# A change to a kernel

A Trainium2 kernel in raw Bass. Each change is traced through the code before it is run; then its result is given, and at the end why.

## The inputs

The reference program's inputs, by name, type and shape:

~~~text
L0_attn_x: float32 [16, 256, 128]
L0_attn_Wq: float32 [128, 128]
L0_attn_Wk: float32 [128, 128]
L0_attn_Wv: float32 [128, 128]
L0_attn_Wp: float32 [128, 128]
L0_attn_bp: float32 [128]
L0_attn_conv_w: float32 [128, 3]
L0_attn_conv_b: float32 [128]
L0_ffn_router_w: float32 [128, 8]
L0_ffn_router_b: float32 [8]
L0_ffn_gate_w: float32 [8, 128, 344]
L0_ffn_up_w: float32 [8, 128, 344]
L0_ffn_down_w: float32 [8, 344, 128]
L0_ffn_sh_gate_w: float32 [128, 344]
L0_ffn_sh_up_w: float32 [128, 344]
L0_ffn_sh_down_w: float32 [344, 128]
~~~

## The kernel

This version passes the check below. Parts that the changes do not touch are left out, as marked.

~~~python
from contextlib import ExitStack
import numpy as np
import concourse.bass as bass
from concourse import mybir
F32 = mybir.dt.float32
F32R = mybir.dt.float32r
I32 = mybir.dt.int32
ALU = mybir.AluOpType
ACT = mybir.ActivationFunctionType
AX = mybir.AxisListType
P = 128
BY_ACT = [0, 1, 4, 5]
NORM_VAR = [3, 11]
class Turn:
    def __init__(self, n, k, r, least):
        self.n, self.k, self.r, self.least = n, k, r, least
    def past(self, depth):
        if isinstance(self.n, int):
            return self.n >= depth
        assert self.least >= depth
        return True
def pipeline(eng, total, lag, ring, step, after={}, loop=True, peeled=1, first=0):
    def at(s, r, k, least):
        def turn(d):
            if isinstance(s, int):
                n = s - d
                return Turn(n, n % ring, n // ring, n) if 0 <= n < total else None
            return Turn(s - d, (k - d) % ring, r + (k - d) // ring, least - d)
        return turn
    def alone(steps):
        for s in steps:
            step(at(s, 0, s % ring, s))
            if s in after:
                after[s]()
    alone(range(first, peeled * ring if loop else total))
    if loop:
        with eng.Fori(peeled, total // ring) as r:
            for k in range(ring):
                step(at(r * ring + k, r, k, peeled * ring + k))
    alone(range(total, total + lag))
def first_turn(d):
    return Turn(0, 0, 0, 0) if d == 0 else None
class Chain:
    def __init__(self, eng, sem, start=0, hold=None):
        self.eng, self.sem, self.n, self.hold = eng, sem, start, hold
    def link(self, ins):
        self.n = self.n + 1
        ins.then_inc(self.sem, 1)
        self.eng.wait_ge(self.sem, self.n)
        if self.hold is not None:
            self.eng.sem_inc(self.hold, 1)
def build(nc, x, wqT, wkvT, wpT, bp, conv_w, conv_b, router_w, router_b,
          gate_w, up_w, down_w, sh_gate_w, sh_up_w, sh_down_w, out, slots, pair_out):
    B, S, D = x.shape
    NT = B * S // P
    G = 4
    NG = NT // G
    GT = G * P
    BG = GT // S
    TB = S // P
    HEADS = 16
    HD = D // HEADS
    E, _, F = gate_w.shape
    FC = [P, P, F - 2 * P]
    NC = len(FC)
    TILES = NT * 2 + E
    REC = D + 4
    LOW, ROW, HIGH = slice(0, 2 + D), slice(2, 2 + D), slice(2, REC)
    GU = 2 * F
    WCOLS = 2 * GU + NC * 2 * P
    TOK = NT * P
    EPS = 1e-5
    assert D == P and len(FC) == 3 and 0 < FC[2] <= P and TILES % 8 == 0
    with ExitStack() as ctx:
        def sb(name, shape, dt=F32):
            return ctx.enter_context(nc.sbuf_tensor(name, shape, dt))
        def sem(name):
            return ctx.enter_context(nc.semaphore(name))
# ... lines 79 to 81 left out
        W = sb("W", [P, E + 1, WCOLS], F32R)
        stage = sb("stage", [P, 2, GU + NC * P])
        split = sb("split", [P, 8192], F32R)
        split_x = sb("split_x", [P, 4, D], F32R)
# ... lines 86 to 89 left out
        before = sb("before", [P, P])
# ... lines 91 to 99 left out
        pad = sb("pad", [P, REC])
        slot_id = sb("slot_id", [P, TILES])
        same_expert = sb("same_expert", [P, E, NT])
        expert_id = sb("expert_id", [P, E])
        expert_id_up = sb("expert_id_up", [P, E])
        tile_ends = sb("tile_ends", [P, 2, TILES])
        tile_expert = sb("tile_expert", [P, TILES], I32)
        slot_lo = sb("slot_lo", [P, NT], I32)
        slot_hi = sb("slot_hi", [P, NT], I32)
        tile_no = sb("tile_no", [P, TILES])
        mv = sb("mv", [P, NT, 2])
        small = sb("small", [P, 14, NT])
# ... lines 112 to 116 left out
        def area(base):
            at = [0]
            def take(*shape):
                n = int(np.prod(shape))
                v = base[:, at[0]:at[0] + n]
                at[0] += n
                if len(shape) == 2:
                    return v.rearrange("p (a b) -> p a b", a=shape[0])
                return v
            return take
        take = area(work)
        xr = take(2, GT)
# ... lines 129 to 139 left out
        L = take(NT, E)
# ... lines 141 to 146 left out
        chosen = take(NT, E)
        first = take(NT, E)
        pos = first
        totals = second.rearrange("p t e -> p (t e)").rearrange("p (e t) -> p e t", e=E)
        stats = work[:, routing_at:routing_at + NT * 6].rearrange("p (t s) -> p t s", s=6)
# ... lines 152 to 155 left out
        FP = NC * P
# ... lines 157 to 161 left out
        take = area(split)
        xh_s = take(2, GT)
        xl_s = take(2, GT)
        hh_s = take(2 * NC, GT)
        hl_s = take(2 * NC, GT)
# ... lines 167 to 169 left out
        hl_e = take(2, FP)
        def w_gu(e, part, which):
            a = part * GU + which * F
            return W[:, e, a:a + F]
        def w_down(e):
            return W[:, e, 2 * GU:WCOLS].rearrange("p (c w) -> p c w", c=NC)
        PS = ctx.enter_context(nc.psum_tensor("PS", [P, 8, 512], F32))
        y_psum = PS[:, 6:8, :].rearrange("p b (t w) -> p (b t) w", w=2 * P)
        kv_psum = PS[:, 1:3, :].rearrange("p b (t w) -> p (b t) w", w=2 * D)
        consts_in = sem("consts_in")
        x_in = [sem(f"x_in{j}") for j in range(NG)]
        pool_const = sem("pool_const")
        masks_ready = sem("masks_ready")
# ... lines 183 to 187 left out
        w_high_act = sem("w_high_act")
        w_split = sem("w_split")
        ln_step = sem("ln_step")
        std_ready = sem("std_ready")
# ... lines 192 to 201 left out
        counts_mm = sem("counts_mm")
        counts_read = sem("counts_read")
        routed = sem("routed")
        tiles_ready = sem("tiles_ready")
        spread = sem("spread")
        xr_in = [sem(f"xr_in{j}") for j in range(2)]
# ... lines 208 to 215 left out
        state_mm = sem("state_mm")
        kvm_ready = sem("kvm_ready")
        num_mm = sem("num_mm")
        num_step = sem("num_step")
# ... lines 220 to 228 left out
        sh_xl = sem("sh_xl")
        sh_gu_mm = sem("sh_gu_mm")
        sh_silu = sem("sh_silu")
        sh_h = sem("sh_h")
# ... lines 233 to 238 left out
        h_clear = sem("h_clear")
# ... lines 240 to 266 left out
        N_CONST = 8
        CLEARS = 9
        @block.sync
        def _(sp):
            for g in range(NG):
                sp.dma_start(acc[:, G * g:G * g + G, :], x_rows[:, G * g:G * g + G, :]).then_inc(x_in[g], 16)
            def load_weights(gate, up, down, k):
                sp.dma_start(stage[:, k, 0:F], gate).then_inc(stage_in[k], 16)
                sp.dma_start(stage[:, k, F:GU], up).then_inc(stage_in[k], 16)
                d = stage[:, k, GU:].rearrange("p (c w) -> p c w", c=NC)
                sp.dma_start(d[:, 0:2, :], down[0:2 * P, :].rearrange("(c p) w -> p c w", p=P)).then_inc(stage_in[k], 16)
                sp.dma_start(d[0:FC[2], 2, :], down[2 * P:F, :]).then_inc(stage_in[k], 16)
            sp.wait_ge(stage_clear, 1)
            load_weights(sh_gate_w, sh_up_w, sh_down_w, 0)
            load_weights(gate_w[0], up_w[0], down_w[0], 1)
            sp.wait_ge(pad_ready, 1)
            def clear_slots(i):
                n = TILES // CLEARS
                sp.dma_start(slot_rows[:, i * n:(i + 1) * n, :],
                             pad[:, :].unsqueeze(1).to_broadcast([P, n, REC])).then_inc(slots_cleared, 16)
            EARLY = CLEARS - (E - 2)
            for i in range(EARLY):
                clear_slots(i)
            for e in range(1, E):
                sp.wait_ge(w_split, e)
                load_weights(gate_w[e], up_w[e], down_w[e], (e + 1) % 2)
                if e >= 2:
                    clear_slots(EARLY + e - 2)
            sp.wait_ge(w_split, E + 1)
            sp.wait_ge(spread, 16 * 2 * NT)
            def xs_load(turn):
                t = turn(0)
                if t.past(2):
                    sp.wait_ge(ex_xT_mm, 4 * t.n - 4)
                    sp.sem_inc(sp_loads, 1)
                    sp.wait_ge(meta_ready, t.n - 1)
                    sp.sem_inc(sp_loads, 1)
                sp.dma_start(xs[:, 4 * t.k:4 * t.k + 4, :],
                             slot_rows[:, bass.ds(t.n * 4, 4), :]).then_inc(xs_in[t.k], 16)
            pipeline(sp, TILES // 4, 0, 2, xs_load)
            for j in range(4):
                sp.wait_ge(y_sent[j], 16 * TILES // 4)
            pair = pair_out.rearrange("(t p) d -> p t d", p=P)
            Q = NT // 4
            for j in range(4):
                sp.dma_start(xT[:, j * Q * P:(j + 1) * Q * P].rearrange("p (t d) -> p t d", d=D),
                             pair[:, j * Q:(j + 1) * Q, :]).then_inc(pair_in[j], 16)
                sp.dma_start(rec[:, j * Q:(j + 1) * Q, ROW],
                             pair[:, NT + j * Q:NT + (j + 1) * Q, :]).then_inc(pair_in[j], 16)
            for j in range(4):
                sp.wait_ge(fin_ready, j + 1)
                sp.dma_start(out_rows[:, j * Q:(j + 1) * Q, :], acc[:, j * Q:(j + 1) * Q, :]).then_inc(stored, 16)
            sp.wait_ge(stored, 64)
        @block.gpsimd
        def _(pool):
            c = Chain(pool, pool_const)
            pool.memset(stage[:, :, GU + 2 * P:], 0.0).then_inc(stage_clear, 1)
            c.link(pool.memset(ident[:, :], 0.0))
            c.link(pool.affine_select(out=ident[:, :], in_=ident[:, :], compare_op=ALU.not_equal, fill=1.0,
# ... lines 326 to 342 left out
            pool.memset(same_expert[:, :, 0:1], 0.0)
            exact = {"allow_small_or_imprecise_dtypes": True}
            pool.iota(expert_id[:, :], [[1, E]], base=0, channel_multiplier=0, **exact)
            pool.iota(expert_id_up[:, :], [[1, E]], base=E, channel_multiplier=0, **exact)
            pool.iota(tile_no[:, :], [[1, TILES]], base=0, channel_multiplier=0, **exact)
            pool.iota(slot_id[:, :], [[P, TILES]], base=0, channel_multiplier=1, **exact)
            pool.memset(vb[:, :, D:D + 1], 1.0)
            pool.iota(rec[:, :, 0], [[P, NT]], base=-TOK, channel_multiplier=1, **exact)
            pool.iota(rec[:, :, REC - 2], [[P, NT]], base=0, channel_multiplier=1, **exact).then_inc(masks_ready, 1)
            by_pool = 0
            for n in range(E + 1):
                if n == 4:
                    pool.wait_ge(consts_in, 16 * N_CONST)
                    pool.wait_ge(xn_ready, NG)
                    pool.tensor_tensor(acc[:, :, :], acc[:, :, :], bpb[:, :].unsqueeze(1).to_broadcast([P, NT, D]),
                                       ALU.add).then_inc(bias_added, 1)
                k, e = n % 2, (n - 1) % (E + 1)
                pool.wait_ge(stage_in[k], 64 * (n // 2 + 1))
                d, d_in = w_down(e), stage[:, k, GU:].rearrange("p (c w) -> p c w", c=NC)
                if n in BY_ACT:
                    pool.wait_ge(w_high_act, BY_ACT.index(n) + 1)
                else:
                    pool.tensor_copy(W[:, e, 0:GU], stage[:, k, 0:GU])
                    pool.tensor_copy(d[:, :, 0:P], d_in).then_inc(w_high, 1)
                    by_pool += 1
                    pool.wait_ge(w_high, by_pool)
                pool.tensor_tensor(W[:, e, GU:2 * GU], stage[:, k, 0:GU], W[:, e, 0:GU].bitcast(F32), ALU.subtract)
                pool.tensor_tensor(d[:, :, P:2 * P], d_in, d[:, :, 0:P].bitcast(F32), ALU.subtract).then_inc(w_split, 1)
            pool.wait_ge(routed, 1)
            pool.wait_ge(slots_cleared, 16 * CLEARS)
# ... lines 373 to 379 left out
            for e in range(E - 1):
                c.link(pool.tensor_scalar(ended, tile_no[:, :], cols[:, 1, e:e + 1], None, ALU.is_ge))
                c.link(pool.tensor_tensor(count, count, ended, ALU.add))
            pool.tensor_copy(tile_expert[:, :], count).then_inc(tiles_ready, 1)
            def slot_data(t):
                pool.wait_ge(xs_in[t.k], 16 * (t.r + 1))
# ... lines 386 to 399 left out
            def send_step(turn):
# ... lines 401 to 404 left out
                for j in range(4):
                    if ahead and j == 2:
                        slot_data(ahead)
                    if t:
# ... lines 409 to 411 left out
                        pool.indirect_dma_start(out=pair_out,
                                                out_offset=bass.IndirectOffsetOnAxis(ap=dest[:, k:k + 1], axis=0),
                                                in_=y_buf[:, j, :], in_offset=None).then_inc(y_sent[j], 16)
            pipeline(pool, TILES // 4, 1, 2, send_step)
        @block.tensor
        def _(pe):
            pe.wait_ge(masks_ready, 1)
            pe.wait_ge(consts_in, 16 * N_CONST)
            def norm_step(turn):
                if t := turn(0):
# ... lines 422 to 424 left out
                    for j in range(G):
                        m = nc.tensor.transpose(PS[:, t.k, j * P:(j + 1) * P], rec[:, t.n * G + j, ROW], ident[:, :])
                    m.then_inc(xT_mm, 1)
                if t := turn(1):
                    pe.wait_ge(xT_out, t.n + 1)
                    for j in range(t.n * G, t.n * G + G):
                        m = nc.tensor.matmul(PS[:, 4, j * E:(j + 1) * E], xT[:, j * P:(j + 1) * P], router_sb[:, :],
                                             start=True, stop=True)
                    m.then_inc(logits_mm, 1)
            pipeline(pe, NG, 1, 2, norm_step, loop=False)
            def count_tokens():
                pe.wait_ge(chosen_ready, 1)
                m = chosen.rearrange("p t e -> p (t e)")
                nc.tensor.matmul(PS[:, 6, 0:NT * E], before[:, :], m, start=True, stop=True)
                nc.tensor.matmul(PS[:, 6, NT * E:2 * NT * E], ones[:, :], m, start=True, stop=True).then_inc(counts_mm, 1)
            def attention_step(turn):
                if t := turn(0):
                    pe.wait_ge(xr_in[t.k], 16 * (t.r + 1))
                    if t.past(1):
                        pe.wait_ge(q_ready, t.n)
                    nc.tensor.matmul(PS[:, 0, :], wq_sb[:, :], xr[:, t.k, :], start=True, stop=True).then_inc(q_mm, 1)
                if t := turn(1):
                    pe.wait_ge(k_ready, t.n + 1)
                    pe.wait_ge(v_act, t.n + 1)
                    if t.past(1):
                        pe.wait_ge(kvm_ready, t.n)
                    for j in range(G):
                        b, i = j // TB, j % TB
                        m = nc.tensor.matmul(PS[:, 3, b * (D + 1):(b + 1) * (D + 1)], kb[:, t.k * G + j, :],
                                             vb[:, t.k * G + j, :], start=(i == 0), stop=(i == TB - 1))
                    m.then_inc(state_mm, 1)
                if t := turn(0):
                    for j in range(G):
                        m = nc.tensor.matmul(PS[:, 1 + j // 2, (j % 2) * 2 * D:(j % 2 + 1) * 2 * D],
                                             xr[:, t.k, j * P:(j + 1) * P], wkv_sb[:, :], start=True, stop=True)
                    m.then_inc(kv_mm, 1)
                if t := turn(2):
                    pe.wait_ge(attn_ready, t.n + 1)
                    if t.past(1):
                        pe.wait_ge(at_ready, t.n)
                    for j in range(G):
                        m = nc.tensor.transpose(PS[:, 6, j * P:(j + 1) * P], attn[:, j, :], ident[:, :])
                    m.then_inc(atT_mm, 1)
                if t := turn(1):
                    pe.wait_ge(kvm_ready, t.n + 1)
                    pe.wait_ge(q_ready, t.n + 1)
                    if t.past(1):
                        pe.wait_ge(attn_ready, t.n)
                    for j in range(G):
                        w = D + HEADS
                        m = nc.tensor.matmul(PS[:, 4 + j // 2, (j % 2) * w:(j % 2 + 1) * w],
                                             qT[:, t.k, j * P:(j + 1) * P], kvm[:, t.k * BG + j // TB, :],
                                             start=True, stop=True)
                    m.then_inc(num_mm, 1)
                if t := turn(2):
                    pe.wait_ge(at_ready, t.n + 1)
                    if t.past(1):
                        pe.wait_ge(proj_added, t.n)
                    for j in range(G):
                        m = nc.tensor.matmul(PS[:, 7, j * D:(j + 1) * D], atT[:, t.k, j * P:(j + 1) * P], wp_sb[:, :],
                                             start=True, stop=True)
                    m.then_inc(proj_mm, 1)
            pipeline(pe, NG, 2, 2, attention_step, peeled=2,
                     after={0: count_tokens, 1: lambda: pe.wait_ge(counts_read, 1)})
            pe.wait_ge(w_split, 1)
            def products(out_ap, left, right):
                (lh, ll), (rh, rl) = left, right
                nc.tensor.matmul(out_ap, lh, rh, start=True, stop=False)
                nc.tensor.matmul(out_ap, lh, rl, start=False, stop=False)
                return nc.tensor.matmul(out_ap, ll, rh, start=False, stop=True)
            def shared_step(turn):
                if gu := turn(1):
                    pe.wait_ge(sh_xl, gu.n + 1)
                    for c in range(NC):
                        if gu.past(1):
                            pe.wait_ge(sh_h, (gu.n - 1) * NC + c + 1)
                        for which in range(2):
                            a = which * F + c * P
                            m = products(PS[0:FC[c], NC * which + c, :],
                                         (W[:, E, a:a + FC[c]], W[:, E, GU + a:GU + a + FC[c]]),
                                         (xh_s[:, gu.k, :], xl_s[:, gu.k, :]))
                        m.then_inc(sh_gu_mm, 1)
                if y := turn(2):
                    pe.wait_ge(sh_hl, y.n * NC + NC)
                    if y.past(1):
                        pe.wait_ge(sh_added, y.n)
                    for j in range(G):
                        m = down(PS[:, 6 + j // 2, (j % 2) * 2 * P:(j % 2 + 1) * 2 * P], w_down(E),
                                 lambda c, h, j=j: (hh_s, hl_s)[h][0:FC[c], y.k * NC + c, j * P:(j + 1) * P])
                    m.then_inc(sh_y_mm, 1)
            def down(out_ap, wd, hidden):
                for c in range(NC):
                    nc.tensor.matmul(out_ap, hidden(c, 0), wd[0:FC[c], c, :], start=(c == 0), stop=False)
                    m = nc.tensor.matmul(out_ap[:, 0:D], hidden(c, 1), wd[0:FC[c], c, 0:P],
                                         start=False, stop=(c == NC - 1))
                return m
            pipeline(pe, NG, 2, 2, shared_step, peeled=2)
            pe.wait_ge(tiles_ready, 1)
            pe.wait_ge(w_split, E + 1)
            pe.wait_ge(h_clear, 1)
            def experts_of(first):
                return list(nc.values_load_multi_w_load_instructions(
                    tile_expert[0:1, bass.ds(first, 4)], engines=(mybir.EngineType.PE,), min_val=0, max_val=E - 1,
                    skip_runtime_bounds_check_because="a count of seven comparisons")[1])
            known = {}
            def expert_step(turn):
                if t := turn(1):
                    if t.k == 7:
                        known.update(enumerate(experts_of(t.n - 3), 4))
                    if t.k % 4 == 0:
                        known.update(enumerate(experts_of(t.n), t.k))
                if t := turn(0):
                    pe.wait_ge(xs_in[t.k // 4], 16 * (t.r + 1))
                    if t.past(1):
                        pe.wait_ge(ex_xl, t.n)
                    nc.tensor.transpose(PS[:, 4, 0:P], xs[:, t.k, ROW],
                                        ident[:, :]).then_inc(ex_xT_mm, 1)
                if t := turn(1):
                    w = W[:, bass.ds(known[t.k], 1), 0:2 * GU].rearrange("p e w -> p (e w)")
                    pe.wait_ge(ex_xl, t.n + 1)
                    if t.past(2):
                        pe.wait_ge(ex_h, t.n - 1)
                    p = t.k % 2
                    g, u = PS[:, p, 0:F], PS[:, 2 + p, 0:F]
                    nc.tensor.matmul(g, xh_e[:, p, :], w[:, 0:F], start=True, stop=False)
                    nc.tensor.matmul(g, xh_e[:, p, :], w[:, GU:GU + F], start=False, stop=False)
                    nc.tensor.matmul(u, xh_e[:, p, :], w[:, F:GU], start=True, stop=False)
                    nc.tensor.matmul(u, xh_e[:, p, :], w[:, GU + F:2 * GU], start=False, stop=False)
                    nc.tensor.matmul(g, xl_e[:, p, :], w[:, 0:F], start=False, stop=True)
                    nc.tensor.matmul(u, xl_e[:, p, :], w[:, F:GU], start=False, stop=True).then_inc(ex_gu_mm, 1)
                if t := turn(2):
                    pe.wait_ge(ex_h, t.n + 1)
                    if t.past(2):
                        pe.wait_ge(ex_hl, t.n - 1)
                    p = t.k % 2
                    for c in range(NC):
                        m = nc.tensor.transpose(PS[:, 6 + p, c * P:(c + 1) * P], h_e[:, p, c * P:(c + 1) * P], ident[:, :])
                    m.then_inc(ex_hT_mm, 1)
                if t := turn(3):
                    wd = W[:, bass.ds(known[t.k], 1), 2 * GU:WCOLS].rearrange("p e (c w) -> p (e c) w", c=NC)
                    pe.wait_ge(ex_hl, t.n + 1)
                    if t.past(1):
                        pe.wait_ge(ex_y, t.n)
                    p = t.k % 2
                    down(PS[:, 5, 0:2 * P], wd,
                         lambda c, h, p=p: (hh_e, hl_e)[h][0:FC[c], p, c * P:(c + 1) * P]).then_inc(ex_y_mm, 1)
            pipeline(pe, TILES, 3, 8, expert_step)
        @block.scalar
        def _(act):
            for dst, src in ((wq_sb, wqT), (wkv_sb, wkvT), (wp_sb, wpT), (cw, conv_w), (router_sb, router_w)):
                act.dma_start(dst[:, :], src).then_inc(consts_in, 16)
            act.dma_start(cb[:, :], conv_b.unsqueeze(1)).then_inc(consts_in, 16)
            act.dma_start(rbias[:, :], router_b.partition_broadcast(P)).then_inc(consts_in, 16)
            act.dma_start(bpb[:, :], bp.partition_broadcast(P)).then_inc(consts_in, 16)
            def high_parts(turns):
                for n in turns:
                    act.wait_ge(stage_in[n % 2], 64 * (n // 2 + 1))
                    e = (n - 1) % (E + 1)
                    nc.scalar.copy(W[:, e, 0:GU], stage[:, n % 2, 0:GU])
                    nc.scalar.copy(w_down(e)[:, :, 0:P],
                                   stage[:, n % 2, GU:].rearrange("p (c w) -> p c w", c=NC)).then_inc(w_high_act, 1)
            def root(h):
                half = slice(h * NT // 2, (h + 1) * NT // 2)
                act.wait_ge(ln_step, NORM_VAR[h])
                nc.scalar.activation(small[:, 1, half], small[:, 0, half], ACT.Sqrt).then_inc(std_ready, 1)
            def norm_step(turn):
                t = turn(0)
                act.wait_ge(xT_mm, t.n + 1)
                nc.scalar.copy(xT[:, t.n * GT:(t.n + 1) * GT], PS[:, t.k, :]).then_inc(xT_out, 1)
            root(0)
            pipeline(act, NG, 0, 2, norm_step, loop=False,
                     after={0: lambda: high_parts(BY_ACT[:1]), 1: lambda: high_parts(BY_ACT[1:2]), 2: lambda: root(1)})
            def first_exponentials():
                act.wait_ge(shifted, 1)
                nc.scalar.activation(ex, ex, ACT.Exp).then_inc(exp_ready, 1)
                high_parts(BY_ACT[2:3])
            def second_exponentials():
                act.wait_ge(shifted, 2)
                nc.scalar.activation(small[:, 5, :], small[:, 5, :], ACT.Exp).then_inc(exp_ready, 1)
                high_parts(BY_ACT[3:])
            def attention_step(turn):
                if t := turn(0):
                    act.dma_start(xr[:, t.k, :], xT[:, bass.ds(t.n * GT, GT)]).then_inc(xr_in[t.k], 16)
                if t := turn(1):
                    act.wait_ge(q_mm, t.n + 1)
                    if t.past(2):
                        act.wait_ge(num_mm, t.n - 1)
                    nc.scalar.activation(qT[:, t.k, :], PS[:, 0, :], ACT.Relu, scale=-1.0).then_inc(act_step, 1)
                    act.wait_ge(act_step, 2 * t.n + 1)
                    nc.scalar.activation(qT[:, t.k, :], qT[:, t.k, :], ACT.Exp, scale=-1.0).then_inc(q_act, 1)
                    act.wait_ge(kv_mm, t.n + 1)
                    if t.past(2):
                        act.wait_ge(state_mm, t.n - 1)
                    kk = kb[:, t.k * G:(t.k + 1) * G, :]
                    nc.scalar.activation(kk, kv_psum[:, :, 0:D], ACT.Relu, scale=-1.0).then_inc(act_step, 1)
                    nc.scalar.copy(vb[:, t.k * G:(t.k + 1) * G, 0:D], kv_psum[:, :, D:2 * D]).then_inc(v_act, 1)
                    act.wait_ge(act_step, 2 * t.n + 2)
                    nc.scalar.activation(kk, kk, ACT.Exp, scale=-1.0).then_inc(k_act, 1)
                if t := turn(1):
                    if t.past(2):
                        act.wait_ge(at_ready, t.n - 1)
                        act.sem_inc(act_holds, 1)
                    nc.scalar.activation(loc[:, t.k, :], xT[:, bass.ds(t.n * GT, GT)], ACT.Identity,
                                         bias=cb[:, 0:1], scale=cw[:, 1:2]).then_inc(loc_act, 1)
            act.wait_ge(xT_out, NG)
            pipeline(act, NG, 1, 2, attention_step, peeled=2,
                     after={0: first_exponentials, 1: second_exponentials})
            act.wait_ge(num_mm, NG)
            def shared_step(turn):
                if t := turn(3):
                    act.wait_ge(sh_y_mm, t.n + 1)
                    if t.past(1):
                        act.wait_ge(sh_added, t.n)
                    nc.scalar.copy(y_s, y_psum[:, :, P:2 * P]).then_inc(sh_y_act, 1)
                gu = turn(1)
                for c in range(NC + 1):
                    if gu and c < NC:
                        act.wait_ge(sh_gu_mm, gu.n * NC + c + 1)
                        if gu.past(1):
                            act.wait_ge(sh_h, (gu.n - 1) * NC + c + 1)
                        nc.scalar.activation(silu_s[0:FC[c], c, :], PS[0:FC[c], c, :], ACT.Silu).then_inc(sh_silu, 1)
                    if gu and c > 0:
                        act.wait_ge(sh_h, gu.n * NC + c)
                        if gu.past(2):
                            act.wait_ge(sh_y_mm, gu.n - 1)
                        f = FC[c - 1]
                        nc.scalar.copy(hh_s[0:f, gu.k * NC + c - 1, :], h_s[0:f, c - 1, :]).then_inc(sh_hh, 1)
                    if c == 0 and (t := turn(0)):
                        if t.past(2):
                            act.wait_ge(sh_gu_mm, NC * (t.n - 1))
                        nc.scalar.copy(xh_s[:, t.k, :], xT[:, bass.ds(t.n * GT, GT)]).then_inc(sh_xh, 1)
            pipeline(act, NG, 3, 2, shared_step, peeled=2)
            def expert_step(turn):
                if t := turn(0):
                    act.wait_ge(ex_xT_mm, t.n + 1)
                    if t.past(2):
                        act.wait_ge(ex_gu_mm, t.n - 1)
                    p = t.k % 2
                    nc.scalar.copy(xh_e[:, p, :], PS[:, 4, 0:P]).then_inc(ex_xh, 1)
                if t := turn(1):
                    p = t.k % 2
                    act.wait_ge(ex_gu_mm, t.n + 1)
                    if t.past(2):
                        act.wait_ge(ex_h, t.n - 1)
                    nc.scalar.activation(silu_e[:, p, :], PS[:, p, 0:F], ACT.Silu).then_inc(ex_silu, 1)
                if t := turn(2):
                    p = t.k % 2
                    act.wait_ge(ex_hT_mm, t.n + 1)
                    if t.past(2):
                        act.wait_ge(ex_y_mm, t.n - 1)
                    nc.scalar.copy(hh_e[:, p, :], PS[:, 6 + p, 0:FP]).then_inc(ex_hh, 1)
                if t := turn(3):
                    p = t.k % 2
                    act.wait_ge(ex_y_mm, t.n + 1)
                    act.wait_ge(meta_ready, 2 * t.r + t.k // 4 + 1)
                    if t.past(2):
                        act.wait_ge(ex_y, t.n - 1)
                    nc.scalar.activation(y_half[:, p, :], PS[:, 5, P:2 * P], ACT.Copy,
                                         scale=wslot[:, t.k:t.k + 1]).then_inc(ex_y_act, 1)
            pipeline(act, TILES, 3, 8, expert_step)
        @block.vector
        def _(dve):
            V = nc.vector
            c = Chain(dve, ln_step)
            for h in range(2):
                half = slice(h * NT // 2, (h + 1) * NT // 2)
                for t in range(NT)[half]:
                    if t % G == 0:
                        dve.wait_ge(x_in[t // G], 16)
                    m = V.bn_stats(stats[:, t, :], acc[:, t, :])
                c.link(m)
                for t in range(NT)[half]:
# ... lines 697 to 713 left out
            def by_token(v):
                return v.unsqueeze(2).to_broadcast([P, NT, E])
            def by_expert(v):
                return v.unsqueeze(1).to_broadcast([P, NT, E])
            (m1, i1, m2, i2, ssum, e2, p1, p2, t1, t2, w1, w2, hi, lo) = (small[:, i, :] for i in range(14))
            dve.wait_ge(masks_ready, 1)
            dve.wait_ge(consts_in, 16 * N_CONST)
            dve.wait_ge(logits_mm, NG)
            c.link(V.tensor_tensor(L, PS[:, 4, 0:NT * E].rearrange("p (t e) -> p t e", e=E), by_expert(rbias[:, :]), ALU.add))
            c.link(V.tensor_reduce(m1, L, AX.X, ALU.max))
            V.tensor_tensor(ex, L, by_token(m1), ALU.subtract).then_inc(shifted, 1)
            def largest(values, m, i, mask):
                c.link(V.tensor_tensor(tmp, values, by_token(m), ALU.is_equal))
                c.link(V.scalar_tensor_tensor(tmp, tmp, -float(E), by_expert(expert_id_up[:, :]), ALU.mult, ALU.add))
                c.link(V.tensor_reduce(i, tmp, AX.X, ALU.min))
                c.link(V.tensor_tensor(mask, by_expert(expert_id[:, :]), by_token(i), ALU.is_equal))
            largest(L, m1, i1, first)
            c.link(V.scalar_tensor_tensor(L2, first, -3.0e38, L, ALU.mult, ALU.add))
            c.link(V.tensor_reduce(m2, L2, AX.X, ALU.max))
            V.tensor_tensor(e2, m2, m1, ALU.subtract).then_inc(shifted, 1)
            largest(L2, m2, i2, second)
            V.tensor_tensor(chosen, first, second, ALU.add).then_inc(chosen_ready, 1)
            n_tiles, ends, base = cols[:, 0, :], cols[:, 1, :], cols[:, 2, :]
            def experts_tiles():
# ... lines 738 to 740 left out
                V.tensor_copy(totals, PS[:, 6, NT * E:2 * NT * E].rearrange("p (t e) -> p e t", e=E))
                V.tensor_copy(pos, PS[:, 6, 0:NT * E].rearrange("p (t e) -> p t e", e=E)).then_inc(counts_read, 1)
                dve.wait_ge(counts_read, 1)
                flat = "p e t -> p (e t)"
                c.link(V.tensor_tensor_scan(upto.rearrange(flat), same_expert[:, :, :].rearrange(flat),
# ... lines 746 to 751 left out
            def pairs_slots():
                c.link(V.tensor_tensor(base, ends, n_tiles, ALU.subtract))
                c.link(V.tensor_scalar(base, base, float(P), None, ALU.mult))
                c.link(V.tensor_tensor(upto, upto, totals, ALU.subtract))
                c.link(V.tensor_tensor(upto, upto, base.unsqueeze(2).to_broadcast([P, E, NT]), ALU.add))
                c.link(V.tensor_tensor(pos, pos, upto.rearrange("p e t -> p t e"), ALU.add))
                c.link(V.tensor_tensor(pos, pos, chosen, ALU.mult))
                dve.wait_ge(bias_added, 1)
            def lower_and_higher():
                c.link(V.tensor_reduce(hi, pos, AX.X, ALU.max))
                c.link(V.tensor_reduce(lo, pos, AX.X, ALU.add))
                c.link(V.tensor_tensor(lo, lo, hi, ALU.subtract))
                V.tensor_scalar(slot_hi[:, :], hi, float(REC // 2), 1.0, ALU.mult, ALU.add)
                V.tensor_scalar(slot_lo[:, :], lo, float(REC // 2), None, ALU.mult)
                dve.wait_ge(exp_ready, 2)
                c.link(V.reciprocal(p1, ssum))
                c.link(V.tensor_tensor(p2, e2, p1, ALU.mult))
# ... lines 769 to 783 left out
            def attention_step(turn):
                if t := turn(1):
                    dve.wait_ge(state_mm, t.n + 1)
                    if t.past(2):
                        dve.wait_ge(num_mm, t.n - 1)
                    st = PS[:, 3, 0:BG * (D + 1)].rearrange("p (b w) -> p b w", b=BG)
                    km = kvm[:, t.k * BG:(t.k + 1) * BG, :]
                    V.tensor_tensor(km[:, :, 0:D], st[:, :, 0:D], head_block[:, :, :].rearrange("p h d -> p (h d)")
                                    .unsqueeze(1).to_broadcast([P, BG, D]), ALU.mult)
                    V.tensor_tensor(km[:, :, D:D + HEADS], st[:, :, D:D + 1].to_broadcast([P, BG, HEADS]),
                                    head_rows[:, :].unsqueeze(1).to_broadcast([P, BG, HEADS]), ALU.mult).then_inc(kvm_ready, 1)
                if t := turn(0):
                    dve.wait_ge(q_act, t.n + 1)
                    V.scalar_tensor_tensor(qT[:, t.k, :], PS[:, 0, :], 0.0, qT[:, t.k, :],
                                           ALU.max, ALU.add).then_inc(q_ready, 1)
                if t := turn(2):
                    dve.wait_ge(atT_mm, t.n + 1)
                    dve.wait_ge(loc_ready, t.n + 1)
                    if t.past(2):
                        dve.wait_ge(proj_mm, t.n - 1)
                    V.tensor_tensor(atT[:, t.k, :], PS[:, 6, :], loc[:, t.k, :], ALU.add).then_inc(at_ready, 1)
                if t := turn(0):
                    dve.wait_ge(k_act, t.n + 1)
                    kk = kb[:, t.k * G:(t.k + 1) * G, :]
                    V.scalar_tensor_tensor(kk, kv_psum[:, :, 0:D], 0.0, kk, ALU.max, ALU.add).then_inc(k_ready, 1)
                if t := turn(1):
                    dve.wait_ge(num_mm, t.n + 1)
                    for b in range(2):
                        m = V.tensor_scalar(den[:, 2 * b:2 * b + 2, :], num_psum[b][:, :, D:D + HEADS], 1e-6, None, ALU.max)
                    m.then_inc(num_step, 1)
                    l3 = loc[:, t.k, :].rearrange(seq, s=S)
                    x3 = xT[:, bass.ds(t.n * GT, GT)].rearrange(seq, s=S)
                    dve.wait_ge(loc_act, t.n + 1)
                    V.scalar_tensor_tensor(l3[:, :, 1:S], x3[:, :, 0:S - 1], cw[:, 0:1], l3[:, :, 1:S],
                                           ALU.mult, ALU.add).then_inc(conv_step, 1)
                    dve.wait_ge(num_step, 2 * t.n + 1)
                    V.reciprocal(rden, den).then_inc(num_step, 1)
                    dve.wait_ge(conv_step, t.n + 1)
                    V.scalar_tensor_tensor(l3[:, :, 0:S - 1], x3[:, :, 1:S], cw[:, 2:3], l3[:, :, 0:S - 1],
                                           ALU.mult, ALU.add).then_inc(loc_ready, 1)
                    dve.wait_ge(num_step, 2 * t.n + 2)
                    if t.past(1):
                        dve.wait_ge(atT_mm, t.n)
                    for b in range(2):
                        m = V.tensor_tensor(attn[:, 2 * b:2 * b + 2, :].rearrange("p t (h d) -> p t h d", d=HD),
                                            num_psum[b][:, :, 0:D].rearrange("p t (h d) -> p t h d", d=HD),
                                            rden[:, 2 * b:2 * b + 2, :].unsqueeze(3).to_broadcast([P, 2, HEADS, HD]),
                                            ALU.mult)
                    m.then_inc(attn_ready, 1)
                if t := turn(2):
                    dve.wait_ge(proj_mm, t.n + 1)
                    a = acc[:, bass.ds(t.n * G, G), :].rearrange("p t d -> p (t d)")
                    V.tensor_tensor(a, PS[:, 7, :], a, ALU.add).then_inc(proj_added, 1)
            def shared_step(turn):
                if t := turn(3):
                    dve.wait_ge(sh_y_act, t.n + 1)
                    a = acc[:, bass.ds(t.n * G, G), :]
                    V.tensor_tensor(a, y_psum[:, :, 0:P], a, ALU.add).then_inc(sh_step, 1)
                    dve.wait_ge(sh_step, t.n + 1)
                    V.tensor_tensor(a, a, y_s, ALU.add).then_inc(sh_added, 1)
                gu = turn(1)
                for c in range(NC + 1):
                    if gu and c < NC:
                        f, m = FC[c], gu.n * NC + c
                        dve.wait_ge(sh_silu, m + 1)
                        if gu.past(1):
                            dve.wait_ge(sh_hl, m - NC + 1)
                        V.tensor_tensor(h_s[0:f, c, :], PS[0:f, NC + c, :], silu_s[0:f, c, :], ALU.mult).then_inc(sh_h, 1)
                    if gu and c > 0:
                        f, c1 = FC[c - 1], c - 1
                        dve.wait_ge(sh_hh, gu.n * NC + c)
                        V.tensor_tensor(hl_s[0:f, gu.k * NC + c1, :], h_s[0:f, c1, :],
                                        hh_s[0:f, gu.k * NC + c1, :].bitcast(F32), ALU.subtract).then_inc(sh_hl, 1)
                    if c == 0 and (t := turn(0)):
                        dve.wait_ge(sh_xh, t.n + 1)
                        V.tensor_tensor(xl_s[:, t.k, :], xT[:, bass.ds(t.n * GT, GT)], xh_s[:, t.k, :].bitcast(F32),
                                        ALU.subtract).then_inc(sh_xl, 1)
            pipeline(dve, NG, 2, 2, attention_step, peeled=2,
                     after={0: experts_tiles, 1: pairs_slots, 2: lower_and_higher, 3: weights,
                            NG: lambda: shared_step(first_turn)})
            V.memset(h_e[:, :, F:FP], 0.0).then_inc(h_clear, 1)
            pipeline(dve, NG, 3, 2, shared_step, peeled=2, first=1)
            def expert_step(turn):
                if t := turn(0):
                    dve.wait_ge(ex_xh, t.n + 1)
                    p = t.k % 2
                    V.tensor_tensor(xl_e[:, p, :], PS[:, 4, 0:P], xh_e[:, p, :].bitcast(F32),
                                    ALU.subtract).then_inc(ex_xl, 1)
                if t := turn(1):
                    p = t.k % 2
                    dve.wait_ge(ex_silu, t.n + 1)
                    if t.past(2):
                        dve.wait_ge(ex_hT_mm, t.n - 1)
                    V.tensor_tensor(h_e[:, p, 0:F], PS[:, 2 + p, 0:F], silu_e[:, p, :], ALU.mult).then_inc(ex_h, 1)
                if t := turn(2):
                    p = t.k % 2
                    dve.wait_ge(ex_hh, t.n + 1)
                    V.tensor_tensor(hl_e[:, p, :], PS[:, 6 + p, 0:FP], hh_e[:, p, :].bitcast(F32),
                                    ALU.subtract).then_inc(ex_hl, 1)
                if t := turn(3):
                    p = t.k % 2
                    dve.wait_ge(ex_y_act, t.n + 1)
                    if t.past(4):
                        dve.wait_ge(y_sent[t.k % 4], 16 * (2 * t.r + t.k // 4))
                    V.scalar_tensor_tensor(y_buf[:, t.k % 4, :], PS[:, 5, 0:P],
                                           wslot[:, t.k:t.k + 1], y_half[:, p, :], ALU.mult, ALU.add).then_inc(ex_y, 1)
            pipeline(dve, TILES, 3, 8, expert_step)
            Q = NT // 4
            for j in range(4):
                dve.wait_ge(pair_in[j], 32)
                a = acc[:, j * Q:(j + 1) * Q, :]
                V.tensor_tensor(a, a, xT[:, j * Q * P:(j + 1) * Q * P].rearrange("p (t d) -> p t d", d=D),
                                ALU.add).then_inc(fin_step, 1)
                dve.wait_ge(fin_step, j + 1)
                V.tensor_tensor(a, a, rec[:, j * Q:(j + 1) * Q, ROW], ALU.add).then_inc(fin_ready, 1)
_SHAPES = [("L0_attn_bp", None), ("L0_attn_conv_w", None), ("L0_attn_conv_b", None), ("L0_ffn_router_w", None),
           ("L0_ffn_router_b", None), ("L0_ffn_gate_w", None), ("L0_ffn_up_w", None), ("L0_ffn_down_w", None),
           ("L0_ffn_sh_gate_w", None), ("L0_ffn_sh_up_w", None), ("L0_ffn_sh_down_w", None)]
def kernel(**inputs):
    import concourse.bacc as bacc
    from concourse.bass_utils import run_bass_kernel_spmd
    nc = bacc.Bacc("TRN2", target_bir_lowering=False, num_devices=1)
    arrays = {}
    def dram(name, a):
        a = np.ascontiguousarray(a)
        arrays[name] = a
        return nc.dram_tensor(name, a.shape, mybir.dt.from_np(a.dtype), kind="ExternalInput").ap()
# ... lines 911 to 915 left out
    out = nc.dram_tensor("out", x.shape, F32, kind="ExternalOutput").ap()
    tokens, d = x.shape[0] * x.shape[1], x.shape[2]
    n_slots = (2 * tokens // P + inputs["L0_ffn_gate_w"].shape[0]) * P
    slots = nc.dram_tensor("slots", (n_slots, d + 4), F32, kind="Internal").ap()
    pair_out = nc.dram_tensor("pair_out", (2 * tokens + n_slots, d), F32, kind="Internal").ap()
    build(nc, x, wqT, wkvT, wpT, *rest, out, slots, pair_out)
    got = run_bass_kernel_spmd(nc, [arrays], core_ids=[0])
    return got.results[0]["out"]
~~~

## The check

Each version is built for the chip and then run in the instruction-level simulator with its race detector on. The run must end, and the outputs must be finite and agree with the reference within bounds. A version can fail by a data race, a semaphore race, a deadlock, NaN or inf, wrong values, a read of memory that it has not written, or a refusal by the build. The simulator fills memory that was never written with NaN and refuses most reads of bytes that still belong to an earlier tile.

## Change 1, to the kernel above

~~~diff
--- before.py
+++ after.py
@@ -37,8 +37,10 @@
         with eng.Fori(peeled, total // ring) as r:
             for k in range(ring):
                 step(at(r * ring + k, r, k, peeled * ring + k))
+        if total - 1 in after:
+            after[total - 1]()
     alone(range(total, total + lag))
-def first_turn(d):
+def first_turn(d=0):
     return Turn(0, 0, 0, 0) if d == 0 else None
 class Chain:
     def __init__(self, eng, sem, start=0, hold=None):
@@ -437,6 +439,26 @@
                 m = chosen.rearrange("p t e -> p (t e)")
                 nc.tensor.matmul(PS[:, 6, 0:NT * E], before[:, :], m, start=True, stop=True)
                 nc.tensor.matmul(PS[:, 6, NT * E:2 * NT * E], ones[:, :], m, start=True, stop=True).then_inc(counts_mm, 1)
+            def products(out_ap, left, right):
+                (lh, ll), (rh, rl) = left, right
+                nc.tensor.matmul(out_ap, lh, rh, start=True, stop=False)
+                nc.tensor.matmul(out_ap, lh, rl, start=False, stop=False)
+                return nc.tensor.matmul(out_ap, ll, rh, start=False, stop=True)
+            def shared_gate_up(t, chunks):
+                pe.wait_ge(sh_xl, t.n + 1)
+                for c in chunks:
+                    if t.past(1):
+                        pe.wait_ge(sh_h, (t.n - 1) * NC + c + 1)
+                    for which in range(2):
+                        a = which * F + c * P
+                        m = products(PS[0:FC[c], NC * which + c, :],
+                                     (W[:, E, a:a + FC[c]], W[:, E, GU + a:GU + a + FC[c]]),
+                                     (xh_s[:, t.k, :], xl_s[:, t.k, :]))
+                    m.then_inc(sh_gu_mm, 1)
+            def shared_begins():
+                pe.wait_ge(w_split, 1)
+                pe.wait_ge(kvm_ready, NG)
+                shared_gate_up(first_turn(0), (0,))
             def attention_step(turn):
                 if t := turn(0):
                     pe.wait_ge(xr_in[t.k], 16 * (t.r + 1))
@@ -465,6 +487,8 @@
                     for j in range(G):
                         m = nc.tensor.transpose(PS[:, 6, j * P:(j + 1) * P], attn[:, j, :], ident[:, :])
                     m.then_inc(atT_mm, 1)
+                    if isinstance(t.n, int) and t.n == NG - 1:
+                        shared_gate_up(first_turn(0), range(1, NC))
                 if t := turn(1):
                     pe.wait_ge(kvm_ready, t.n + 1)
                     pe.wait_ge(q_ready, t.n + 1)
@@ -485,25 +509,11 @@
                                              start=True, stop=True)
                     m.then_inc(proj_mm, 1)
             pipeline(pe, NG, 2, 2, attention_step, peeled=2,
-                     after={0: count_tokens, 1: lambda: pe.wait_ge(counts_read, 1)})
-            pe.wait_ge(w_split, 1)
-            def products(out_ap, left, right):
-                (lh, ll), (rh, rl) = left, right
-                nc.tensor.matmul(out_ap, lh, rh, start=True, stop=False)
-                nc.tensor.matmul(out_ap, lh, rl, start=False, stop=False)
-                return nc.tensor.matmul(out_ap, ll, rh, start=False, stop=True)
+                     after={0: count_tokens, 1: lambda: pe.wait_ge(counts_read, 1),
+                            NG: shared_begins})
             def shared_step(turn):
-                if gu := turn(1):
-                    pe.wait_ge(sh_xl, gu.n + 1)
-                    for c in range(NC):
-                        if gu.past(1):
-                            pe.wait_ge(sh_h, (gu.n - 1) * NC + c + 1)
-                        for which in range(2):
-                            a = which * F + c * P
-                            m = products(PS[0:FC[c], NC * which + c, :],
-                                         (W[:, E, a:a + FC[c]], W[:, E, GU + a:GU + a + FC[c]]),
-                                         (xh_s[:, gu.k, :], xl_s[:, gu.k, :]))
-                        m.then_inc(sh_gu_mm, 1)
+                if t := turn(1):
+                    shared_gate_up(t, range(NC))
                 if y := turn(2):
                     pe.wait_ge(sh_hl, y.n * NC + NC)
                     if y.past(1):
@@ -518,10 +528,6 @@
                     m = nc.tensor.matmul(out_ap[:, 0:D], hidden(c, 1), wd[0:FC[c], c, 0:P],
                                          start=False, stop=(c == NC - 1))
                 return m
-            pipeline(pe, NG, 2, 2, shared_step, peeled=2)
-            pe.wait_ge(tiles_ready, 1)
-            pe.wait_ge(w_split, E + 1)
-            pe.wait_ge(h_clear, 1)
             def experts_of(first):
                 return list(nc.values_load_multi_w_load_instructions(
                     tile_expert[0:1, bass.ds(first, 4)], engines=(mybir.EngineType.PE,), min_val=0, max_val=E - 1,
@@ -537,6 +543,8 @@
                     pe.wait_ge(xs_in[t.k // 4], 16 * (t.r + 1))
                     if t.past(1):
                         pe.wait_ge(ex_xl, t.n)
+                    else:
+                        pe.wait_ge(sh_h, NG * NC)
                     nc.tensor.transpose(PS[:, 4, 0:P], xs[:, t.k, ROW],
                                         ident[:, :]).then_inc(ex_xT_mm, 1)
                 if t := turn(1):
@@ -568,7 +576,12 @@
                     p = t.k % 2
                     down(PS[:, 5, 0:2 * P], wd,
                          lambda c, h, p=p: (hh_e, hl_e)[h][0:FC[c], p, c * P:(c + 1) * P]).then_inc(ex_y_mm, 1)
-            pipeline(pe, TILES, 3, 8, expert_step)
+            pipeline(pe, NG, 2, 2, shared_step, peeled=2, first=2,
+                     after={NG: lambda: expert_step(first_turn)})
+            pe.wait_ge(tiles_ready, 1)
+            pe.wait_ge(w_split, E + 1)
+            pe.wait_ge(h_clear, 1)
+            pipeline(pe, TILES, 3, 8, expert_step, first=1)
         @block.scalar
         def _(act):
             for dst, src in ((wq_sb, wqT), (wkv_sb, wkvT), (wp_sb, wpT), (cw, conv_w), (router_sb, router_w)):
@@ -653,7 +666,6 @@
                         if t.past(2):
                             act.wait_ge(sh_gu_mm, NC * (t.n - 1))
                         nc.scalar.copy(xh_s[:, t.k, :], xT[:, bass.ds(t.n * GT, GT)]).then_inc(sh_xh, 1)
-            pipeline(act, NG, 3, 2, shared_step, peeled=2)
             def expert_step(turn):
                 if t := turn(0):
                     act.wait_ge(ex_xT_mm, t.n + 1)
@@ -681,7 +693,9 @@
                         act.wait_ge(ex_y, t.n - 1)
                     nc.scalar.activation(y_half[:, p, :], PS[:, 5, P:2 * P], ACT.Copy,
                                          scale=wslot[:, t.k:t.k + 1]).then_inc(ex_y_act, 1)
-            pipeline(act, TILES, 3, 8, expert_step)
+            pipeline(act, NG, 3, 2, shared_step, peeled=2,
+                     after={NG: lambda: expert_step(first_turn)})
+            pipeline(act, TILES, 3, 8, expert_step, first=1)
         @block.vector
         def _(dve):
             V = nc.vector
@@ -860,9 +874,8 @@
                                         ALU.subtract).then_inc(sh_xl, 1)
             pipeline(dve, NG, 2, 2, attention_step, peeled=2,
                      after={0: experts_tiles, 1: pairs_slots, 2: lower_and_higher, 3: weights,
-                            NG: lambda: shared_step(first_turn)})
+                            NG - 1: lambda: shared_step(first_turn)})
             V.memset(h_e[:, :, F:FP], 0.0).then_inc(h_clear, 1)
-            pipeline(dve, NG, 3, 2, shared_step, peeled=2, first=1)
             def expert_step(turn):
                 if t := turn(0):
                     dve.wait_ge(ex_xh, t.n + 1)
@@ -887,7 +900,9 @@
                         dve.wait_ge(y_sent[t.k % 4], 16 * (2 * t.r + t.k // 4))
                     V.scalar_tensor_tensor(y_buf[:, t.k % 4, :], PS[:, 5, 0:P],
                                            wslot[:, t.k:t.k + 1], y_half[:, p, :], ALU.mult, ALU.add).then_inc(ex_y, 1)
-            pipeline(dve, TILES, 3, 8, expert_step)
+            pipeline(dve, NG, 3, 2, shared_step, peeled=2, first=1,
+                     after={NG: lambda: expert_step(first_turn)})
+            pipeline(dve, TILES, 3, 8, expert_step, first=1)
             Q = NT // 4
             for j in range(4):
                 dve.wait_ge(pair_in[j], 32)
~~~

### Trace

1. The hunks, in order.
- `pipeline`: after the `Fori` loop, `after[total - 1]` is now called; `first_turn` gets a default argument.
- PE: `products` moves up; new `shared_gate_up(t, chunks)` (waits `sh_xl`, `sh_h`; writes banks `c` and `NC + c`; increments `sh_gu_mm`) and `shared_begins` (waits `w_split`, `kvm_ready`; chunk 0, banks 0 and 3).
- PE `attention_step`: after the last `atT_mm` transposes, chunks 1 and 2 of shared group 0 (banks 1, 4, 2, 5).
- PE attention pipeline gets `after[NG] = shared_begins`; `shared_step` calls `shared_gate_up`.
- PE: the shared pipeline and the waits on `tiles_ready`, `w_split`, `h_clear` move down.
- PE `expert_step`: tile 0 waits `sh_h >= NG * NC` before its transpose into bank 4.
- PE: shared pipeline starts at `first=2`, expert tile 0's first stage runs after step NG, expert pipeline starts at `first=1`.
- ACT: the same early expert stage after shared step NG; expert pipeline `first=1`.
- DVE: `shared_step(first_turn)` moves from `after[NG]` to `after[NG - 1]`; early expert stage after shared step NG; expert pipeline `first=1`.

2. Sizes. `TILES = NT * 2 + E`, `TILES % 8 == 0` and E = 8 ("a count of seven comparisons"). `CLEARS = 9` divides TILES, and `2 * NT * E` fits one 512-column bank, so NT = 32, TILES = 72, NG = 8, NC = 3. With `peeled=2`, `ring=2`, steps 0 to 3 run alone, 4 to 7 in the loop, 8 onward in the tail. Key 7 falls inside the loop, so only the new call after the loop runs it. It runs once, and only DVE's attention pipeline has a key equal to `total - 1`.

3. Where does DVE's moved call now stand? After attention step 7 and before step 8. `shared_step(first_turn)` has `turn(3)` and `turn(1)` empty, so only the `c == 0` branch runs:
`dve.wait_ge(sh_xh, t.n + 1)`, that is `sh_xh >= 1`, then the write of `xl_s[:, 0, :]` and `sh_xl` to 1.
DVE issues nothing of step 8 until this wait is met.

4. Who increments `sh_xh`? Among the printed lines only ACT's `nc.scalar.copy(xh_s[:, t.k, :], ...).then_inc(sh_xh, 1)` in its `shared_step`. That pipeline comes after `act.wait_ge(num_mm, NG)`, a line the diff leaves in place. So `sh_xh` reaches 1 only after `num_mm` reaches 8.

5. Who brings `num_mm` to 8? PE's block `if t := turn(1)` ending in `m.then_inc(num_mm, 1)`, one increment per group. The eighth belongs to t.n = 7, which is PE step 8. That block opens with `pe.wait_ge(kvm_ready, t.n + 1)`, so `kvm_ready >= 8`, and also `q_ready >= 8` and `attn_ready >= 7`.

6. Who brings `kvm_ready` to 8? DVE's first block in `attention_step`, `if t := turn(1)`, ending in `.then_inc(kvm_ready, 1)`. By hand: step 1 gives 1, step 4 gives 4, step 7 (t.n = 6) gives 7, step 8 (t.n = 7) gives 8. The other two waits are met by step 7: `q_ready` is 8 from `turn(0)` with t.n = 7, `attn_ready` is 7 from t.n = 6. Can `kvm_ready` reach 8 another way? No other printed line increments it, and the exact counts of the passing waits leave no room for a further source. The eighth increment lies in DVE step 8, behind the wait of step 3.

7. The cycle. DVE waits `sh_xh >= 1` with `kvm_ready` at 7. ACT waits `num_mm >= 8` with `num_mm` at 7. PE in step 8 finishes the state matmuls and the transposes of group 6, then waits `kvm_ready >= 8`. Each waits on the next. In the earlier version the call stood at `after[NG]`, after step 8, where `kvm_ready` was already 8. The waits are counts fixed by program order, so no schedule avoids the cycle.

8. Is a fault met before that point? Up to DVE's step 7, ACT's `num_mm` wait and PE's step 8, the issued instructions are those of the passing version. The added test `isinstance(t.n, int) and t.n == NG - 1` under `turn(2)` is false at step 8 (t.n = 6), short-circuits inside the loop, and holds only at step 9. All new PSUM writes lie beyond the stall.

9. Does the build object? `products` and `shared_gate_up` are defined before use. `down` and `expert_step` are defined before the moved shared pipeline is called. `expert_step(first_turn)` touches only `turn(0)`, with `t.k = 0`, `t.r = 0`; `known` is filled at step 1, where `turn(1)` has `t.k % 4 == 0`, and `first=1` keeps that step. In the loop `t.past(1)` returns True, so the new `else` is reached only for tile 0. The moved matmuls keep their operands: SBUF inputs, at most 512 fp32 columns into one bank. No buffer grows.

10. `shared_begins`, had it been reached. It writes bank 0, last read by DVE's `scalar_tensor_tensor` that gives `q_ready` 8, which PE awaited in step 8. It writes bank 3, last read by the two `km` instructions, and `pe.wait_ge(kvm_ready, NG)` covers them. The removed `pe.wait_ge(w_split, 1)` reappears as its first line. Each `products` call opens with `start=True` on its own bank. Nothing is open here.

11. Chunks 1 and 2 at PE step 9. Banks 4 and 5 hold the numerators; `pe.wait_ge(attn_ready, t.n + 1)` with value 8 precedes them and follows DVE's last reads. Banks 1 and 2 are `kv_psum`; PE's step 8 waited `k_ready >= 8` and `v_act >= 8`, which follow the last reads of group 7. `sh_gu_mm` counts 1, then 2 and 3; `first=2` skips steps 0 and 1, whose only work was group 0's gate and up, so step 2 continues at 4. The counts agree.

12. The early expert stage. Bank 4 is read by DVE for chunk 1 of group 7; `pe.wait_ge(sh_h, NG * NC)` asks 24, given in DVE's shared step 8, before its own early stage. The stage needs neither `tile_expert`, `W` nor `h_e`, so the three moved waits may follow it. Whether `xh_e` and `xl_e` overlap `hh_s` or `hl_s` in `split` depends on lines 167 to 169, which are left out. The `xs` load waits on `spread`, incremented in lines also left out. The early stage is not reached.

13. Weighing. Steps 3 to 7 give a three-engine cycle, DVE on `sh_xh`, ACT on `num_mm`, PE on `kvm_ready`, certain on every schedule and met at the end of the attention loop. Everything that runs before it is unchanged, and step 9 finds no ground for a refusal. A possible overlap in `split` would come later and ranks below. The forecast is a deadlock.

Verdict before the run: it deadlocks (chance of passing: 2 in 100).

### Result

The version deadlocked.

~~~text
DeadlockException: Deadlock detected!
simulate(): machine quiescent with 15 timeline(s) still parked — deadlock:
  Core 0: ACT waits for PE, PE waits for DVE, DVE waits for ACT.
  The program has branches, so an instruction said to be still to come may never run.
  Core 0: ACT is stuck at I-2679 (TensorCopy, kernel.py:668): num_mm (Sem148) is 7 and must be >= 8. 
~~~

## Trying a fix

Steps 3 to 7 found it: ACT's `num_mm` (7, must be >= 8) is that cycle. DVE's wait on `sh_xh` must follow the eighth `kvm_ready`. Key `NG` supplies this; weakening ACT's wait could expose buffers in left-out lines.

~~~diff
--- before.py
+++ after.py
@@ -875,5 +875,5 @@
             pipeline(dve, NG, 2, 2, attention_step, peeled=2,
                      after={0: experts_tiles, 1: pairs_slots, 2: lower_and_higher, 3: weights,
-                            NG - 1: lambda: shared_step(first_turn)})
+                            NG: lambda: shared_step(first_turn)})
             V.memset(h_e[:, :, F:FP], 0.0).then_inc(h_clear, 1)
             def expert_step(turn):
~~~

DVE step 8 now raises `kvm_ready` to 8, PE raises `num_mm` to 8, and ACT can fill `xh_s`. PE's `shared_begins` then gets `sh_xl` 1, and `sh_gu_mm` still counts 1, 2, 3. The PE overlap and the early expert stage stay. The remaining risk is memory sharing: ACT may write `silu_s` chunks 0 and 1 before attention step 9 ends, and `xh_e` likely shares `split` with `xh_s`. Passing is favoured. Chance of passing: 80 in 100.

The patched version passed the check.

The run confirms that the cycle is gone and reports no race; the patched version was not run on a chip. The patch cures the fault. It gives up DVE's `xl_s` write before attention step 8, and `after[total - 1]` now runs nothing. "must follow the eighth `kvm_ready`" holds only while ACT's copy into `xh_s` stays behind its `num_mm` wait. The texts on buffer sharing guessed at left-out layout lines.

## Why change 1 failed

The rule comes from the code: a wait must not stand, in an engine's program order, ahead of an increment on which it depends. Before the change DVE's call ran at `after[NG]`, behind the step that completes `kvm_ready`.

A chip would hang too (not run): the counts are fixed by program order, and the Trainium skill, "Debugging Trainium Hangs", names unsatisfiable semaphore waits as a usual cause of hangs.

The trace in hindsight. Steps 3 to 7 decided it and hold: step 6 counted `kvm_ready` at 7 after DVE's step 7, and the message confirms the three-engine cycle.

Step 2 inferred NT = 32 and NG = 8; "must be >= 8" confirms NG. Step 4 excluded other increments of `sh_xh` from printed lines alone, and step 6 those of `kvm_ready` from printed lines and the exact counts of the waits; the stall agrees. Step 12 left the overlap in `split` and the `spread` wait open on left-out lines. The patched version keeps those early expert stages and PE's early chunks of steps 10 and 11 unchanged, and the simulator found no fault there. The build doubt of step 9 is settled: the program ran.

To carry over. When a stage that holds a wait is moved earlier in its engine's program, follow its wait back through each producer's preceding waits. Check that none needs an increment that the moved engine now issues after the new position. If one does, move the producer's stage along with it, where its buffers are free, or leave the waiting stage behind that increment.
